# A change to a kernel

A Trainium2 kernel in raw Bass. Each change is traced through the code before it is run; then its result is given, and at the end why.

## The kernel

This version passes the check below. Parts that the changes do not touch are left out, as marked.

~~~python
from contextlib import ExitStack
import concourse.bass as bass
from concourse import mybir
F32 = mybir.dt.float32
BF16 = mybir.dt.bfloat16
I32 = mybir.dt.int32
ALU = mybir.AluOpType
ACT = mybir.ActivationFunctionType
P = 128
P_ASEM = 0.6
EPS = 1e-5
TOPK = 6
GROUPS = 8
TOPK_GROUPS = 4
RING = 4
# ... lines 16 to 18 left out
def gated_xattn_moe(nc, x, ctx, g_xattn, g_ffn, w_adj, b_adj, w_router, corr_bias, gate_w, up_w, down_w,
                    sh_gate_w, sh_up_w, sh_down_w, out):
    B, N, H = x.shape
    D = ctx.shape[2]
    E, _, M = gate_w.shape
    T = B * N
    J = T // P
    HALVES = N // P
    K = H // P
    M2 = M - P
    SH = sh_gate_w.shape[1] // M
# ... lines 30 to 42 stand in the diff
            return stack.enter_context(nc.sbuf_tensor(name, shape, dt))
        def bank(name):
            return stack.enter_context(nc.psum_tensor(name, [P, 512], F32))
        def sem(name):
            return stack.enter_context(nc.semaphore(name))
        rows_dram = nc.dram_tensor("rows_dram", [IDLE + P, ROW], F32, kind="Internal").ap()
        sums_dram = [nc.dram_tensor(f"sum{i}_dram", [T + P, H], F32, kind="Internal").ap() for i in range(SUMS)]
        wgu = sb("wgu", [P, E, K, 2 * M])
        wd0 = sb("wd0", [P, E, H])
        wd1 = sb("wd1", [M2, E, H])
        sgu = sb("sgu", [P, SH, K, 2 * M])
        sd0 = sb("sd0", [P, SH, H])
        sd1 = sb("sd1", [M2, SH, H])
        xs = sb("xs", [P, J, H])
        rows = sb("rows", [P, J, ROW])
        xn = rows[:, :, 0:H]
        comb = rows[:, :, H:H + E]
        xnT = sb("xnT", [P, K, T])
        ctxT = xnT[0:D, 0, :]
        ident = sb("ident", [P, P])
        before = sb("before", [P, P], BF16)
        ones = sb("ones", [P, P], BF16)
        pad_rows = sb("pad_rows", [P, ROW])
# ... lines 66 to 68 left out
        part_f = sb("part_f", [P, 1])
        wij = sb("wij", [D, 2])
        wj_wide = sb("wj_wide", [D, P])
        badj = sb("badj", [P, 1])
        gates = sb("gates", [P, 2])
        tg = sb("tg", [P, 2])
        kx = sb("kx", [P, 2])
        cb = sb("cb", [P, E])
        wr = sb("wr", [P, K, E])
# ... lines 78 to 83 stand in the diff
        sib = sb("sib", [P, J])
        scores = sb("scores", [P, J, E])
        gkey = sb("gkey", [P, J, GROUPS + 8 - TOPK_GROUPS])
        gmark = sb("gmark", [P, J, GROUPS + 8 - TOPK_GROUPS])
        best = sb("best", [P, J, 8])
        key = sb("key", [P, J, E + 8 - TOPK])
        mark = sb("mark", [P, J, E + 8 - TOPK])
        chosen = sb("chosen", [P, J, E])
        chosen_b = sb("chosen_b", [P, J, E], BF16)
# ... lines 93 to 100 left out
        tile_of = sb("tile_of", [P, 2])
        used = sb("used", [P, 1])
        tiles = sb("tiles", [2, P], I32)
        pad_at = sb("pad_at", [1, E], I32)
        idx = sb("idx", [P, RING], I32)
        wt = sb("wt", [P, RING])
        sg = sb("sg", [P, 2, M])
        h = sb("h", [P, 2, M])
        hT = sb("hT", [P, 2, 2, P])
        y = sb("y", [P, RING, H])
# ... lines 111 to 131 stand in the diff
        s_pool = sem("s_pool")
        s_table = sem("s_table")
# ... lines 134 to 140 stand in the diff
        s_gu, s_silu, s_h, s_hT, s_hTc, s_y, s_yc = (sem(n) for n in
            ("s_gu", "s_silu", "s_h", "s_hT", "s_hTc", "s_y", "s_yc"))
        s_xT, s_xTc, s_wt, s_idx = sem("s_xT"), sem("s_xTc"), sem("s_wt"), sem("s_idx")
# ... lines 144 to 150 stand in the diff
        block = stack.enter_context(nc.Block())
        def load_experts(eng, half):
            for e in range(half * FIRST, (half + 1) * FIRST, 4):
                for w, cols in ((gate_w, slice(0, M)), (up_w, slice(M, 2 * M))):
                    eng.dma_start(wgu[:, e:e + 4, :, cols].rearrange("p e k m -> p (e k) m"),
                                  w[e:e + 4].rearrange("e (k p) m -> p (e k) m", p=P)).then_inc(s_expw[half], 16)
                eng.dma_start(wd0[:, e:e + 4, :], down_w[e:e + 4, 0:P, :].rearrange("e p c -> p e c")).then_inc(s_expw[half], 16)
                eng.dma_start(wd1[:, e:e + 4, :], down_w[e:e + 4, P:M, :].rearrange("e p c -> p e c")).then_inc(s_expw[half], 16)
        @block.sync
        def _(sp):
# ... lines 161 to 167 stand in the diff
                sp.dma_start(sgu[:, s, :, 0:M], sh_gate_w[:, cols].rearrange("(k p) m -> p k m", p=P)).then_inc(s_shw, 16)
                sp.dma_start(sgu[:, s, :, M:2 * M], sh_up_w[:, cols].rearrange("(k p) m -> p k m", p=P)).then_inc(s_shw, 16)
                sp.dma_start(sd0[:, s, :], sh_down_w[s * M:s * M + P, :]).then_inc(s_shw, 16)
                sp.dma_start(sd1[:, s, :], sh_down_w[s * M + P:(s + 1) * M, :]).then_inc(s_shw, 16)
            load_experts(sp, 0)
            load_experts(sp, 1)
# ... lines 174 to 180 stand in the diff
            sp.wait_ge(s_pads, 16 * (E + 1))
            sp.wait_ge(s_scat, 16 * J * TOPK)
            sp.wait_ge(s_tiles, 1)
# ... lines 184 to 204 stand in the diff
                             xs[:, b * HALVES:(b + 1) * HALVES, :]).then_inc(s_out, 16)
            sp.wait_ge(s_out, 16 * B)
        @block.gpsimd
        def _(pool):
            made = [0]
            def chain(ins):
                made[0] += 1
                ins.then_inc(s_pool, 1)
                pool.wait_ge(s_pool, made[0])
            chain(pool.memset(ident[:, :], 0.0))
            pool.affine_select(out=ident[:, :], in_=ident[:, :], compare_op=ALU.not_equal, fill=1.0,
                               base=0, pattern=[[-1, P]], channel_multiplier=1).then_inc(s_const, 1)
            pool.memset(power[:, :], -0.5)
            pool.memset(ones[:, :], 1.0).then_inc(s_const, 1)
            chain(pool.memset(before[:, :], 0.0))
            chain(pool.affine_select(out=before[:, :], in_=before[:, :], compare_op=ALU.is_ge, fill=1.0,
                                     base=0, pattern=[[-1, P]], channel_multiplier=1))
            pool.iota(part_i[:, :], pattern=[[0, 1]], base=0, channel_multiplier=1)
            chain(pool.iota(region_i[:, :], pattern=[[REGION, E]], base=1, channel_multiplier=0))
            pool.tensor_copy(region[:, :], region_i[:, :])
            pool.tensor_copy(part_f[:, :], part_i[:, :])
            pool.iota(rows[:, :, H + E:ROW].bitcast(I32).rearrange("p j o -> p (j o)"), pattern=[[P, J]], base=0,
                      channel_multiplier=1).then_inc(s_const, 1)
# ... lines 228 to 239 stand in the diff
                    pool.indirect_dma_start(rows_dram[:, :], bass.IndirectOffsetOnAxis(ap=row_i[:, j, k:k + 1], axis=0),
                                            rows[:, j, :], None).then_inc(s_scat, 16)
# ... lines 242 to 252 stand in the diff
                pool.wait_ge(s_yc, t + (J + 1))
                pool.sem_inc(s_go, 1)
                pool.indirect_dma_start(sums_dram[s % SUMS][:, :], bass.IndirectOffsetOnAxis(ap=idx[:, s:s + 1], axis=0),
# ... lines 256 to 264 stand in the diff
                act.dma_start(wij[:, c:c + 1], w_adj[:, c * D:(c + 1) * D].rearrange("o d -> d o")).then_inc(s_small, 16)
# ... lines 266 to 273 stand in the diff
            for c in range(2):
                act.wait_ge(s_ctxT, c + 1)
# ... lines 276 to 303 stand in the diff
                                     ACT.Copy).then_inc(s_xTc, 1)
            def scale_y(t, s, reused, i):
                act.wait_ge(s_y, t + (J + 1))
                act.wait_ge(s_wt, t + 1)
                if reused:
# ... lines 309 to 330 stand in the diff
            pe.wait_ge(s_ctx, 16)
            for j in range(J):
# ... lines 333 to 349 stand in the diff
                        pe.wait_ge(s_xnTc, j - 3)
# ... lines 351 to 367 stand in the diff
                mine = chosen_b[:, b * GROUP:(b + 1) * GROUP, :]
                place = pos_banks[b][:, 0:GROUP * E]
                nc.tensor.matmul(place, before[:, :], mine.rearrange("p j e -> p (j e)"), start=True, stop=False)
                for j in range(b * GROUP):
                    nc.tensor.matmul(place.rearrange("p (j e) -> p j e", e=E), ones[:, :],
                                     chosen_b[:, j:j + 1, :].to_broadcast([P, GROUP, E]), start=False, stop=False)
                for d in range(1, GROUP):
                    ins = nc.tensor.matmul(pos_banks[b][:, d * E:GROUP * E], ones[:, :],
# ... lines 376 to 387 stand in the diff
                ins.then_inc(s_gu, 1)
            def turn_h(n, par):
                pe.wait_ge(s_h, n + 1)
# ... lines 391 to 413 stand in the diff
                    ins = nc.tensor.transpose(pX[par][:, k * P:(k + 1) * P], xg[:, s, k * P:(k + 1) * P], ident[:, :])
                ins.then_inc(s_xT, 1)
            def routed_gate_up(t, par, e):
                pe.wait_ge(s_xTc, t + 1)
                gate_up(None, par, lambda k: xT[:, par, k, :], lambda k: wgu[:, bass.ds(e, 1), k, :])
            pe.wait_ge(s_expw[0], 16 * FIRST)
# ... lines 420 to 451 stand in the diff
            V = nc.vector
            def link(ins):
# ... lines 454 to 496 stand in the diff
                    ins = V.max(best[:, j, :], keys[:, j, 0:n])
                link(ins)
                link(V.memset(best[:, js.start:js.stop, top:8], ABSENT))
                for j in js:
# ... lines 501 to 507 stand in the diff
                link(V.tensor_tensor(sfc[:, g, :], scores[:, g, :],
                                     cb[:, :].unsqueeze(1).to_broadcast([P, GROUP, E]), ALU.add))
                four = sfc[:, g, :].rearrange("p j (g e) -> p (j g) e", e=PER)
                a, c, d, f = (pair[:, i, g.start * GROUPS:g.stop * GROUPS] for i in range(4))
                V.tensor_tensor(a, four[:, :, 0], four[:, :, 1], ALU.max)
                V.tensor_tensor(c, four[:, :, 0], four[:, :, 1], ALU.min)
                V.tensor_tensor(d, four[:, :, 2], four[:, :, 3], ALU.max)
                link(V.tensor_tensor(f, four[:, :, 2], four[:, :, 3], ALU.min))
# ... lines 516 to 519 left out
                link(V.tensor_tensor(gkey[:, g, 0:GROUPS], a.rearrange("p (j g) -> p j g", g=GROUPS),
                                     c.rearrange("p (j g) -> p j g", g=GROUPS), ALU.add))
                choose(js, gmark, gkey, GROUPS, TOPK_GROUPS)
                link(V.tensor_scalar(gmark[:, g, 0:GROUPS], gmark[:, g, 0:GROUPS], CHOSEN, BARRED, ALU.is_lt, ALU.mult))
                for j in js:
                    ins = V.tensor_tensor(key[:, j, 0:E].rearrange("p (g e) -> p g e", e=PER),
                                          sfc[:, j, :].rearrange("p (g e) -> p g e", e=PER),
                                          gmark[:, j, 0:GROUPS].unsqueeze(2).to_broadcast([P, GROUPS, PER]), ALU.add)
                link(ins)
                choose(js, mark, key, E, TOPK)
                V.tensor_scalar(chosen_b[:, g, :], mark[:, g, 0:E], CHOSEN, None, ALU.is_equal).then_inc(s_chosen, 1)
# ... lines 531 to 536 stand in the diff
                link(V.tensor_tensor(mark[:, g, 0:E], mark[:, g, 0:E], chosen[:, g, :], ALU.mult))
                for j in js:
# ... lines 539 to 548 stand in the diff
            link(V.tensor_tensor_scan(tend[:, :], ntile[:, :], zero_e[:, :], 0.0, ALU.add, ALU.add))
            link(V.tensor_tensor(tbase[:, :], tend[:, :], ntile[:, :], ALU.subtract))
            link(V.tensor_scalar(past[:, :], tend[:, :], part_f[:, 0:1], None, ALU.is_le))
            link(V.tensor_scalar(cur[:, :], tbase[:, :], part_f[:, 0:1], None, ALU.is_le))
            link(V.tensor_tensor(cur[:, :], cur[:, :], past[:, :], ALU.subtract))
            link(V.reduce_sum(used[:, :], cur[:, :], axis=mybir.AxisListType.X))
            link(V.reduce_sum(tile_of[:, 0:1], past[:, :], axis=mybir.AxisListType.X))
            link(V.tensor_scalar(tile_of[:, 0:1], tile_of[:, 0:1], float(E - 1), None, ALU.min))
            link(V.scalar_tensor_tensor(tbase[:, :], tbase[:, :], -float(P), region[:, :], op0=ALU.mult, op1=ALU.add))
            link(V.tensor_tensor(cur[:, :], cur[:, :], tbase[:, :], ALU.mult))
            link(V.reduce_sum(tile_of[:, 1:2], cur[:, :], axis=mybir.AxisListType.X))
            link(V.tensor_scalar(part_f[:, :], part_f[:, :], float(P), -float(IDLE + 1), ALU.mult, ALU.add))
# ... lines 561 to 588 stand in the diff
                V.tensor_copy(wt[:, s:s + 1], xg[:, s, bass.ds(e + H, 1)]).then_inc(s_wt, 1)
# ... lines 590 to 620 stand in the diff
def kernel(**inputs):
    import numpy as _np
    import concourse.bacc as _bacc
    from concourse import mybir as _mybir
    from concourse.bass_utils import run_bass_kernel_spmd as _run
    nc = _bacc.Bacc("TRN2", target_bir_lowering=False, num_devices=1)
    arrays, args = {}, []
    for name in _INS:
# ... lines 629 to 631 left out
    for i, (shape, dtype) in enumerate(_OUTS):
# ... lines 633 to 638 left out
~~~

## The check

Each version is built for the chip and then run in the instruction-level simulator with its race detector on. The run must end, and the outputs must be finite and agree with the reference within bounds. A version can fail by a data race, a semaphore race, a deadlock, NaN or inf, wrong values, a read of memory that it has not written, or a refusal by the build. The simulator fills memory that was never written with NaN and refuses most reads of bytes that still belong to an earlier tile. The race detector takes semaphore waits and drains, with what follows from them, as order. Queue order serves between TensorE's matmuls and transposes, except in the row-tile case below; on another engine it does not order a compute instruction's write after an earlier compute instruction's read, whatever the distance. It also counts as data races, when nothing orders them, two engines on one PSUM bank and 32-partition quadrant, reads included; two matmuls from different row tiles of one tiling mode into one bank and quadrant; and two Pool instructions in which different Q7 cores both read or both write the same 16 partitions, the cores being counted from each operand's start partition. A wait on an engine's compute instruction covers its earlier compute instructions. Most reads of SBUF or PSUM bytes last written under another tensor's name are refused, padding included.

## Change 1, to the kernel above

~~~diff
--- before.py
+++ after.py
@@ -30,13 +30,15 @@
     PER = E // GROUPS
     PAIRS = T * TOPK
     TILES = (PAIRS - E) // P + E
-    TILES += -TILES % RING
+    FULL, REST = TILES // RING, TILES % RING
     ROW = H + E + 1
     REGION = T + P
     IDLE = E * REGION
     GROUP = J // B
-    SUMS = 4
+    SUMS = 2
     FIRST = E // 2
+    ACT_PADS = J
+    TABLE_TURN = 8
     UNITS = J * SH
     with ExitStack() as stack:
         def sb(name, shape, dt=F32):
@@ -78,6 +80,7 @@
         stats = sb("stats", [P, J, 6])
         mv = sb("mv", [P, J, 2])
         rstd = sb("rstd", [P, J])
+        rstd2 = sb("rstd2", [P, J])
         power = sb("power", [P, J])
         xa = sb("xa", [P, J])
         xc = sb("xc", [P, J])
@@ -111,21 +114,24 @@
         rows_flat = rows[:, :, :].rearrange("p j c -> p (j c)")
         xg = rows_flat[:, 0:RING * ROW].rearrange("p (s c) -> p s c", s=RING)
         xT = rows_flat[:, RING * ROW:RING * ROW + 2 * H].rearrange("p (s k t) -> p s k t", s=2, k=K)
-        wide = [xnT[:, :, :].rearrange("p k t -> p (k t)")] + [
-            wgu[:, a:a + 3, :, :].rearrange("p e k m -> p (e k m)")[:, 0:J * H] for a in (0, 3)]
-        sums = [rows_flat[:, 0:J * H].rearrange("p (j c) -> p j c", c=H)] + [w.rearrange("p (j c) -> p j c", c=H) for w in wide]
+        sums = [w.rearrange("p (j c) -> p j c", c=H) for w in
+                (rows_flat[:, 0:J * H], xnT[:, :, :].rearrange("p k t -> p (k t)"))]
         ctx_sb = y[:, 0:2, :].rearrange("p a (b d) -> p (a b) d", d=D)
         sig = y[:, 0:4, :]
         sfc = y[:, 0, :].rearrange("p (j e) -> p j e", e=E)
+        scoresT = hT[0:E, :, :, :].rearrange("p a k t -> p (a k t)")[:, 0:GROUP * P]
         pair = chosen[:, :, :].rearrange("p j e -> p (j e)").rearrange("p (a b) -> p a b", a=4)
         pX = [bank(f"pX{i}") for i in range(2)]
         pG = [bank(f"pG{i}") for i in range(2)]
         pH = [bank(f"pH{i}") for i in range(2)]
         pY = [bank(f"pY{i}") for i in range(2)]
-        xn_banks = [pX[0], pX[1], pY[0], pY[1]]
-        pos_banks = [pG[0], pG[1], pG[0], pG[1]]
-        count_bank, table_bank = pH[0], pH[1]
-        s_x, s_ctx, s_small, s_wr = sem("s_x"), sem("s_ctx"), sem("s_small"), sem("s_wr")
+        sj_banks = [pG[0], pG[1], pY[0], pY[1]]
+        xn_banks = [pX[0], pX[1], pG[0], pG[1]]
+        si_bank, logit_bank, score_bank = pH[0], pH[0], pH[1]
+        pos_banks = [pX[0], pX[1], pX[0], pX[1]]
+        count_bank, table_bank = pX[0], pX[1]
+        s_xin = [sem(f"s_xin{b}") for b in range(B)]
+        s_ctx, s_small, s_cb, s_wr = sem("s_ctx"), sem("s_small"), sem("s_cb"), sem("s_wr")
         s_shw, s_expw = sem("s_shw"), [sem("s_expw0"), sem("s_expw1")]
         s_const, s_clear = sem("s_const"), sem("s_clear")
         s_dve = sem("s_dve")
@@ -134,7 +140,8 @@
         s_tanh, s_ctxT, s_ctxTc, s_wide, s_sj, s_sib = (sem(n) for n in
             ("s_tanh", "s_ctxT", "s_ctxTc", "s_wide", "s_sj", "s_sib"))
         s_var, s_rstd, s_sig, s_x1 = sem("s_var"), sem("s_rstd"), sem("s_sig"), sem("s_x1")
-        s_xn, s_xnT, s_xnTc, s_logit, s_score = (sem(n) for n in ("s_xn", "s_xnT", "s_xnTc", "s_logit", "s_score"))
+        s_xn, s_xnT, s_xnTc, s_logit, s_scoreT, s_scored, s_score = (sem(n) for n in
+            ("s_xn", "s_xnT", "s_xnTc", "s_logit", "s_scoreT", "s_scored", "s_score"))
         s_chosen, s_pos, s_count, s_slot, s_tile_of, s_tableT, s_tiles, s_pad_at = (sem(n) for n in
             ("s_chosen", "s_pos", "s_count", "s_slot", "s_tile_of", "s_tableT", "s_tiles", "s_pad_at"))
         s_pads, s_scat = sem("s_pads"), sem("s_scat")
@@ -144,7 +151,7 @@
         s_go = sem("s_go")
         s_load = [sem(f"s_load{i}") for i in range(RING)]
         s_add = [sem(f"s_add{i}") for i in range(RING)]
-        s_sums = [sem(f"s_sums{b}") for b in range(B)]
+        s_sums = [[sem(f"s_sum{i}_{b}") for b in range(B)] for i in range(SUMS)]
         s_fin, s_out = sem("s_fin"), sem("s_out")
         x_rows = x.rearrange("b (h p) c -> p (b h) c", p=P)
         out_rows = out.rearrange("b (h p) c -> p (b h) c", p=P)
@@ -161,7 +168,7 @@
             sp.dma_start(ctx_sb, ctx.rearrange("b (h p) d -> p (b h) d", p=P)).then_inc(s_ctx, 16)
             for b in range(B):
                 sp.dma_start(xs[:, b * HALVES:(b + 1) * HALVES, :],
-                             x_rows[:, b * HALVES:(b + 1) * HALVES, :]).then_inc(s_x, 16)
+                             x_rows[:, b * HALVES:(b + 1) * HALVES, :]).then_inc(s_xin[b], 16)
             sp.dma_start(wr[:, :, :], w_router.rearrange("(k p) e -> p k e", p=P)).then_inc(s_wr, 16)
             for s in range(SH):
                 cols = slice(s * M, (s + 1) * M)
@@ -174,7 +181,7 @@
             sp.wait_ge(s_const, 4)
             sp.dma_start(rows_dram[IDLE:IDLE + P, :], pad_rows[:, :]).then_inc(s_pads, 16)
             sp.wait_ge(s_pad_at, 1)
-            with sp.Fori(0, E // 4) as q:
+            with sp.Fori(0, (E - ACT_PADS) // 4) as q:
                 for i in range(4):
                     at = sp.value_load(pad_at[0:1, bass.ds(q * 4 + i, 1)], min_val=0, max_val=IDLE - P)
                     sp.dma_start(rows_dram[bass.ds(at, P), :], pad_rows[:, :]).then_inc(s_pads, 16)
@@ -184,21 +191,26 @@
             def load(t, s):
                 at = sp.value_load(tiles[1:2, bass.ds(t, 1)], min_val=0, max_val=IDLE)
                 sp.dma_start(xg[:, s, :], rows_dram[bass.ds(at, P), :]).then_inc(s_load[s], 16)
+            def reload(i, s):
+                t = i * RING + s
+                sp.wait_ge(s_xT, t - (RING - 1))
+                sp.wait_ge(s_wt, t - (RING - 1))
+                sp.wait_ge(s_idx, t - (RING - 1))
+                load(t, s)
             for s in range(RING):
                 load(s, s)
-            with sp.Fori(1, TILES // RING) as i:
+            with sp.Fori(1, FULL) as i:
                 for s in range(RING):
-                    t = i * RING + s
-                    sp.wait_ge(s_xT, t - (RING - 1))
-                    sp.wait_ge(s_wt, t - (RING - 1))
-                    sp.wait_ge(s_idx, t - (RING - 1))
-                    load(t, s)
-            for s in range(RING):
-                sp.wait_ge(s_add[s], 16 * (TILES // RING))
-            for b in range(B):
-                js = slice(b * HALVES, (b + 1) * HALVES)
-                for i, into in enumerate(sums):
-                    sp.dma_start(into[:, js, :], sums_dram[i][0:T, :].rearrange("(j p) c -> p j c", p=P)[:, js, :]).then_inc(s_sums[b], 16)
+                    reload(i, s)
+            for s in range(REST):
+                reload(FULL, s)
+            for i in ((TILES - 2) % SUMS, (TILES - 1) % SUMS):
+                for s in range(i, RING, SUMS):
+                    sp.wait_ge(s_add[s], 16 * (FULL + (s < REST)))
+                for b in range(B):
+                    js = slice(b * HALVES, (b + 1) * HALVES)
+                    sp.dma_start(sums[i][:, js, :],
+                                 sums_dram[i][0:T, :].rearrange("(j p) c -> p j c", p=P)[:, js, :]).then_inc(s_sums[i][b], 16)
             for b in range(B):
                 sp.wait_ge(s_fin, b + 1)
                 sp.dma_start(out_rows[:, b * HALVES:(b + 1) * HALVES, :],
@@ -228,12 +240,15 @@
             chain(pool.memset(pad_rows[:, :], 0.0))
             chain(pool.iota(pad_rows[:, H + E:ROW].bitcast(I32), pattern=[[0, 1]], base=T, channel_multiplier=1))
             pool.sem_inc(s_const, 1)
+            pool.wait_ge(s_var, 1)
+            pool.tensor_tensor(out=rstd[:, :], in0=rstd[:, :], in1=power[:, :], op=ALU.pow).then_inc(s_rstd, 1)
+            for b in range(B):
+                g = slice(b * GROUP, (b + 1) * GROUP)
+                pool.wait_ge(s_var, b + 2)
+                pool.tensor_tensor(out=rstd2[:, g], in0=rstd2[:, g], in1=power[:, g], op=ALU.pow).then_inc(s_rstd, 1)
             for i in range(SUMS):
                 pool.dma_start(sums_dram[i].rearrange("(j p) c -> p j c", p=P),
                                pad_rows[:, 0:H].unsqueeze(1).to_broadcast([P, J + 1, H])).then_inc(s_clear, 16)
-            for n in range(2):
-                pool.wait_ge(s_var, n + 1)
-                pool.tensor_tensor(out=rstd[:, :], in0=rstd[:, :], in1=power[:, :], op=ALU.pow).then_inc(s_rstd, 1)
             for j in range(J):
                 pool.wait_ge(s_slot, j // GROUP + 1)
                 for k in range(TOPK):
@@ -242,11 +257,9 @@
             pool.wait_ge(s_clear, 16 * SUMS)
             def turn(i, s, first=False):
                 t = i * RING + s
-                if first:
-                    pool.wait_ge(s_load[s], 16)
-                else:
-                    pool.wait_ge(s_load[s], 16 * i + 16)
-                    pool.wait_ge(s_add[s], 16 * i)
+                pool.wait_ge(s_load[s], 16 * i + 16)
+                if not first or s >= SUMS:
+                    pool.wait_ge(s_add[(s - SUMS) % RING], 16 * i + (16 if s >= SUMS else 0))
                 pool.sem_inc(s_go, 1)
                 pool.tensor_copy(idx[:, s:s + 1], xg[:, s, H + E:ROW].bitcast(I32)).then_inc(s_idx, 1)
                 pool.wait_ge(s_idx, t + 1)
@@ -256,9 +269,11 @@
                                         y[:, s, :], None, compute_op=ALU.add).then_inc(s_add[s], 16)
             for s in range(RING):
                 turn(0, s, first=True)
-            with pool.Fori(1, TILES // RING) as i:
+            with pool.Fori(1, FULL) as i:
                 for s in range(RING):
                     turn(i, s)
+            for s in range(REST):
+                turn(FULL, s)
         @block.scalar
         def _(act):
             for c in range(2):
@@ -266,8 +281,8 @@
             act.dma_start(gates[:, 0:1], g_xattn.partition_broadcast(P)).then_inc(s_small, 16)
             act.dma_start(gates[:, 1:2], g_ffn.partition_broadcast(P)).then_inc(s_small, 16)
             act.dma_start(badj[:, :], b_adj.partition_broadcast(P)).then_inc(s_small, 16)
-            act.dma_start(cb[:, :], corr_bias.partition_broadcast(P)).then_inc(s_small, 16)
-            act.wait_ge(s_small, 96)
+            act.dma_start(cb[:, :], corr_bias.partition_broadcast(P)).then_inc(s_cb, 16)
+            act.wait_ge(s_small, 80)
             nc.scalar.activation(tg[:, :], gates[:, :], ACT.Sigmoid).then_inc(s_table, 1)
             act.wait_ge(s_table, 1)
             nc.scalar.activation(tg[:, :], gates[:, :], ACT.Tanh).then_inc(s_tanh, 1)
@@ -276,28 +291,35 @@
                 nc.scalar.activation(ctxT[:, c * 512:(c + 1) * 512], pX[c][0:D, :], ACT.Copy).then_inc(s_ctxTc, 1)
             act.wait_ge(s_sib, 1)
             for j in range(J):
-                b = j // HALVES
-                if j == 0:
-                    act.wait_ge(s_sj, B + 1)
+                nc.scalar.activation(xs[:, j, :], xs[:, j, :], ACT.Identity, scale=xa[:, j:j + 1],
+                                     bias=xc[:, j:j + 1]).then_inc(s_sig, 1)
+                if j % HALVES == 0:
+                    act.wait_ge(s_sj, j // HALVES + 2)
                 if j >= 4:
                     act.wait_ge(s_x1, j - 3)
-                nc.scalar.activation(sig[:, j % 4, :], pG[b // 2][:, (b % 2) * N:(b % 2 + 1) * N], ACT.Sigmoid,
+                nc.scalar.activation(sig[:, j % 4, :], sj_banks[j // HALVES][:, 0:N], ACT.Sigmoid,
                                      bias=sib[:, j:j + 1]).then_inc(s_sig, 1)
-            for j in range(0, J):
-                act.wait_ge(s_xnT, j + 1)
-                nc.scalar.activation(xnT[:, :, j * P:(j + 1) * P],
-                                     xn_banks[j % 4][:, 0:K * P].rearrange("p (k t) -> p k t", k=K),
-                                     ACT.Copy).then_inc(s_xnTc, 1)
-                if j % GROUP == GROUP - 1:
-                    b = j // GROUP
-                    act.wait_ge(s_logit, b + 1)
-                    nc.scalar.activation(scores[:, b * GROUP:(b + 1) * GROUP, :].rearrange("p j e -> p (j e)"),
-                                         pH[b % 2][:, 0:GROUP * E], ACT.Sigmoid).then_inc(s_score, 1)
+            for b in range(B):
+                for j in range(b * GROUP, (b + 1) * GROUP):
+                    act.wait_ge(s_xnT, j + 1)
+                    nc.scalar.activation(xnT[:, :, j * P:(j + 1) * P],
+                                         xn_banks[j % 4][:, 0:K * P].rearrange("p (k t) -> p k t", k=K),
+                                         ACT.Copy).then_inc(s_xnTc, 1)
+                act.wait_ge(s_logit, b + 1)
+                nc.scalar.activation(scoresT[:, :], logit_bank[0:E, 0:GROUP * P], ACT.Sigmoid).then_inc(s_scoreT, 1)
+                act.wait_ge(s_scored, b + 1)
+                nc.scalar.activation(scores[:, b * GROUP:(b + 1) * GROUP, :].rearrange("p j e -> p (j e)"),
+                                     score_bank[:, 0:GROUP * E], ACT.Copy).then_inc(s_score, 1)
             def silu(n, par):
                 act.wait_ge(s_gu, n + 1)
                 nc.scalar.activation(sg[:, par, :], pG[par][:, 0:M], ACT.Silu).then_inc(s_silu, 1)
             for n in range(UNITS):
                 silu(n, n % 2)
+                if n >= UNITS - ACT_PADS:
+                    e = E - UNITS + n
+                    act.wait_ge(s_pad_at, 1)
+                    at = act.value_load(pad_at[0:1, e:e + 1], min_val=0, max_val=IDLE - P)
+                    act.dma_start(rows_dram[bass.ds(at, P), :], pad_rows[:, :]).then_inc(s_pads, 16)
             def copy_xT(t, par):
                 act.wait_ge(s_xT, t + 1)
                 nc.scalar.activation(xT[:, par, :, :].rearrange("p k t -> p (k t)"), pX[par][:, 0:K * P],
@@ -309,22 +331,28 @@
                     act.wait_ge(s_add[s], i * 16)
                 nc.scalar.activation(y[:, s, :], pY[s % 2][:, 0:H], ACT.Copy, scale=wt[:, s:s + 1]).then_inc(s_yc, 1)
             copy_xT(0, 0)
+            copy_xT(1, 1)
             silu(UNITS, 0)
-            copy_xT(1, 1)
-            def turn(i, s, left, reused=True):
+            def turn(i, s, left=RING, first=False):
                 t = i * RING + s
+                if left > 2:
+                    copy_xT(t + 2, s % 2)
                 if left > 1:
                     silu(t + (UNITS + 1), (s + 1) % 2)
-                if left > 2:
-                    copy_xT(t + 2, s % 2)
-                scale_y(t, s, reused, i)
+                if s:
+                    scale_y(t - 1, s - 1, not first, i)
+                elif not first:
+                    scale_y(t - 1, RING - 1, i > 1 if isinstance(i, int) else True, i - 1)
             for s in range(RING):
-                turn(0, s, TILES, reused=False)
-            with act.Fori(1, TILES // RING - 1) as i:
+                turn(0, s, first=True)
+            for s in range(RING):
+                turn(1, s)
+            with act.Fori(2, FULL) as i:
                 for s in range(RING):
-                    turn(i, s, TILES)
-            for s in range(RING):
-                turn(TILES // RING - 1, s, RING - s)
+                    turn(i, s)
+            for s in range(REST):
+                turn(FULL, s, REST - s)
+            scale_y(TILES - 1, REST - 1, True, FULL)
         @block.tensor
         def _(pe):
             pe.wait_ge(s_const, 1)
@@ -333,17 +361,16 @@
                 ins = nc.tensor.transpose(pX[j // 4][0:D, (j % 4) * P:(j % 4 + 1) * P], ctx_sb[:, j, :], ident[:, :])
                 if j % 4 == 3:
                     ins.then_inc(s_ctxT, 1)
-            pe.wait_ge(s_small, 96)
+            pe.wait_ge(s_small, 80)
             pe.wait_ge(s_wide, 1)
             pe.wait_ge(s_ctxTc, 2)
             for j in range(J):
-                ins = nc.tensor.matmul(pH[0][:, j:j + 1], ctxT[:, j * P:(j + 1) * P], wij[:, 0:1], start=True, stop=True)
+                ins = nc.tensor.matmul(si_bank[:, j:j + 1], ctxT[:, j * P:(j + 1) * P], wij[:, 0:1], start=True, stop=True)
             ins.then_inc(s_sj, 1)
             for b in range(B):
-                nc.tensor.matmul(pG[b // 2][:, (b % 2) * N:(b % 2 + 1) * N], wj_wide[:, :],
+                nc.tensor.matmul(sj_banks[b][:, 0:N], wj_wide[:, :],
                                  ctxT[:, b * N:(b + 1) * N], start=True, stop=True).then_inc(s_sj, 1)
-            pe.wait_ge(s_wr, 16)
-            for b in range(B):
+            def router(b):
                 for j in range(b * GROUP, (b + 1) * GROUP):
                     pe.wait_ge(s_xn, j + 1)
                     if j >= 4:
@@ -351,17 +378,18 @@
                     for k in range(K):
                         ins = nc.tensor.transpose(xn_banks[j % 4][:, k * P:(k + 1) * P], xn[:, j, k * P:(k + 1) * P], ident[:, :])
                     ins.then_inc(s_xnT, 1)
+                pe.wait_ge(s_xnTc, (b + 1) * GROUP)
+                for k in range(K):
+                    ins = nc.tensor.matmul(logit_bank[0:E, 0:GROUP * P], wr[:, k, :],
+                                           xnT[:, k, b * GROUP * P:(b + 1) * GROUP * P], start=(k == 0), stop=(k == K - 1))
+                ins.then_inc(s_logit, 1)
+                pe.wait_ge(s_scoreT, b + 1)
+                if b:
+                    pe.wait_ge(s_score, b)
                 for g in range(GROUP):
-                    j = b * GROUP + g
-                    pe.wait_ge(s_xnTc, j + 1)
-                    if b >= 2:
-                        pe.wait_ge(s_score, b - 1)
-                    for k in range(K):
-                        ins = nc.tensor.matmul(pH[b % 2][:, g * E:(g + 1) * E], xnT[:, k, j * P:(j + 1) * P], wr[:, k, :],
-                                               start=(k == 0), stop=(k == K - 1))
-                ins.then_inc(s_logit, 1)
-            pe.wait_ge(s_const, 3)
-            for b in range(B):
+                    ins = nc.tensor.transpose(score_bank[:, g * E:(g + 1) * E], scoresT[:, g * P:(g + 1) * P], ident[0:E, 0:E])
+                ins.then_inc(s_scored, 1)
+            def places(b):
                 pe.wait_ge(s_chosen, b + 1)
                 if b >= 2:
                     pe.wait_ge(s_slot, b - 1)
@@ -376,12 +404,6 @@
                                            mine[:, 0:GROUP - d, :].rearrange("p j e -> p (j e)"),
                                            start=False, stop=(d == GROUP - 1))
                 ins.then_inc(s_pos, 1)
-            for j in range(J):
-                ins = nc.tensor.matmul(count_bank[:, 0:E], ones[:, :], chosen_b[:, j, :], start=(j == 0), stop=(j == J - 1))
-            ins.then_inc(s_count, 1)
-            pe.wait_ge(s_tile_of, 1)
-            nc.tensor.transpose(table_bank[0:2, 0:P], tile_of[:, :], ident[:, :]).then_inc(s_tableT, 1)
-            pe.wait_ge(s_tiles, 1)
             def gate_up(n, par, left, w):
                 for k in range(K):
                     ins = nc.tensor.matmul(pG[par][:, 0:2 * M], left(k), w(k), start=(k == 0), stop=(k == K - 1))
@@ -391,23 +413,47 @@
                 nc.tensor.transpose(pH[par][:, 0:P], h[:, par, 0:P], ident[:, :])
                 nc.tensor.transpose(pH[par][0:M2, P:2 * P], h[:, par, P:M], ident[:, :]).then_inc(s_hT, 1)
             def down(n, par, bank, w0, w1, start, stop):
-                pe.wait_ge(s_hTc, n + 1)
                 nc.tensor.matmul(bank[:, 0:H], hT[:, par, 0, :], w0, start=start, stop=False)
                 ins = nc.tensor.matmul(bank[:, 0:H], hT[0:M2, par, 1, :], w1, start=False, stop=stop)
                 if stop:
                     ins.then_inc(s_y, 1)
-            pe.wait_ge(s_shw, 16 * 4 * SH)
             def shared_gate_up(n):
                 gate_up(n, n % 2, lambda k: xnT[:, k, (n // SH) * P:(n // SH + 1) * P], lambda k: sgu[:, n % SH, k, :])
-            shared_gate_up(0)
-            for n in range(UNITS):
-                turn_h(n, n % 2)
-                if n + 1 < UNITS:
-                    shared_gate_up(n + 1)
+            def shared_down(n):
                 j, part = n // SH, n % SH
                 if part == 0 and j >= 2:
                     pe.wait_ge(s_yc, j - 1)
                 down(n, n % 2, pY[j % 2], sd0[:, part, :], sd1[:, part, :], part == 0, part == SH - 1)
+            def shared_turn(n):
+                if n + 1 < UNITS:
+                    shared_gate_up(n + 1)
+                turn_h(n, n % 2)
+                if n:
+                    shared_down(n - 1)
+            pe.wait_ge(s_wr, 16)
+            for b in range(B - 1):
+                router(b)
+            pe.wait_ge(s_const, 3)
+            places(0)
+            router(B - 1)
+            pe.wait_ge(s_shw, 16 * 4 * SH)
+            shared_gate_up(0)
+            for b in range(1, B):
+                shared_turn(b - 1)
+                places(b)
+            pe.wait_ge(s_slot, B - 1)
+            for j in range(J):
+                ins = nc.tensor.matmul(count_bank[:, 0:E], ones[:, :], chosen_b[:, j, :], start=(j == 0), stop=(j == J - 1))
+            ins.then_inc(s_count, 1)
+            for n in range(B - 1, TABLE_TURN):
+                shared_turn(n)
+            pe.wait_ge(s_tile_of, 1)
+            nc.tensor.transpose(table_bank[0:2, 0:P], tile_of[:, :], ident[:, :]).then_inc(s_tableT, 1)
+            for n in range(TABLE_TURN, UNITS):
+                shared_turn(n)
+            pe.wait_ge(s_hTc, UNITS)
+            shared_down(UNITS - 1)
+            pe.wait_ge(s_tiles, 1)
             def transpose_x(s, rounds, par):
                 pe.wait_ge(s_load[s], 16 * rounds)
                 for k in range(K):
@@ -420,32 +466,39 @@
             def look_up(t):
                 return pe.value_load(tiles[0:1, bass.ds(t, 1)], min_val=0, max_val=E - 1)
             transpose_x(0, 1, 0)
-            e_now = look_up(0)
-            routed_gate_up(0, 0, e_now)
             transpose_x(1, 1, 1)
-            def turn(i, s, left, e):
-                t = i * RING + s
-                turn_h(t + UNITS, s % 2)
-                e_next = None
-                if left > 1:
-                    e_next = look_up(t + 1)
-                    routed_gate_up(t + 1, (s + 1) % 2, e_next)
-                if left > 2:
-                    transpose_x((s + 2) % RING, i + (1 if s + 2 < RING else 2), s % 2)
-                pe.wait_ge(s_yc, t + (J - 1))
-                down(t + UNITS, s % 2, pY[s % 2], wd0[:, bass.ds(e, 1), :], wd1[:, bass.ds(e, 1), :], True, True)
-                return e_next
+            e_first = look_up(0)
+            routed_gate_up(0, 0, e_first)
+            def routed_down(t, par, e):
+                down(t + UNITS, par, pY[par], wd0[:, bass.ds(e, 1), :], wd1[:, bass.ds(e, 1), :], True, True)
+            def iteration(i, first=False, tiles=RING):
+                before_e = None if first else look_up(i * RING - 1)
+                e = look_up(i * RING)
+                for s in range(tiles):
+                    left = tiles - s if tiles < RING else RING
+                    t = i * RING + s
+                    e_next = None
+                    if left > 2:
+                        transpose_x((s + 2) % RING, i + (1 if s + 2 < RING else 2), s % 2)
+                    if left > 1:
+                        e_next = look_up(t + 1)
+                        routed_gate_up(t + 1, (s + 1) % 2, e_next)
+                    turn_h(t + UNITS, s % 2)
+                    if before_e is not None:
+                        routed_down(t - 1, (s + 1) % 2, before_e)
+                    before_e, e = e, e_next
+                return before_e
             early = (FIRST - 1) // RING
-            def iteration(i, last):
-                e = look_up(i * RING)
-                for s in range(RING):
-                    e = turn(i, s, RING - s if last else TILES, e)
-            with pe.Fori(0, early) as i:
-                iteration(i, False)
+            iteration(0, first=True)
+            with pe.Fori(1, early) as i:
+                iteration(i)
             pe.wait_ge(s_expw[1], 16 * FIRST)
-            with pe.Fori(early, TILES // RING - 1) as i:
-                iteration(i, False)
-            iteration(TILES // RING - 1, True)
+            with pe.Fori(early, FULL) as i:
+                iteration(i)
+            e_last = iteration(FULL, tiles=REST)
+            pe.wait_ge(s_hTc, TILES + UNITS)
+            pe.wait_ge(s_yc, TILES - 2 + J)
+            routed_down(TILES - 1, (REST - 1) % 2, e_last)
         @block.vector
         def _(dve):
             made = [0]
@@ -454,43 +507,52 @@
                 made[0] += 1
                 ins.then_inc(s_dve, 1)
                 dve.wait_ge(s_dve, made[0])
-            dve.wait_ge(s_small, 96)
+            dve.wait_ge(s_small, 80)
             V.tensor_copy(wj_wide[:, :], wij[:, 1:2].to_broadcast([D, P])).then_inc(s_wide, 1)
             V.memset(gkey[:, :, :], ABSENT)
             V.memset(key[:, :, :], ABSENT)
             V.memset(zero_e[:, :], 0.0)
+            for j in range(J):
+                if j % HALVES == 0:
+                    dve.wait_ge(s_xin[j // HALVES], 16)
+                ins = V.bn_stats(stats[:, j, :], xs[:, j, :])
+            link(ins)
+            for j in range(J):
+                ins = V.bn_aggr(mv[:, j, :], stats[:, j, :])
+            link(ins)
+            V.tensor_scalar(rstd[:, :], mv[:, :, 1], EPS, None, ALU.add).then_inc(s_var, 1)
             dve.wait_ge(s_tanh, 1)
             V.tensor_scalar(kx[:, 0:1], tg[:, 0:1], 1.0 - P_ASEM, None, ALU.mult)
             link(V.tensor_scalar(kx[:, 1:2], tg[:, 0:1], P_ASEM, None, ALU.mult))
-            def norm_stats(n):
-                for j in range(J):
-                    if n == 0 and j % HALVES == 0:
-                        dve.wait_ge(s_x, 16 * B)
-                    ins = V.bn_stats(stats[:, j, :], xs[:, j, :])
-                link(ins)
-                for j in range(J):
-                    ins = V.bn_aggr(mv[:, j, :], stats[:, j, :])
-                link(ins)
-                V.tensor_scalar(rstd[:, :], mv[:, :, 1], EPS, None, ALU.add).then_inc(s_var, 1)
-                dve.wait_ge(s_rstd, n + 1)
-            norm_stats(0)
+            dve.wait_ge(s_rstd, 1)
             link(V.tensor_scalar(xa[:, :], rstd[:, :], kx[:, 0:1], None, ALU.mult))
             link(V.scalar_tensor_tensor(xc[:, :], mv[:, :, 0], -1.0, xa[:, :], op0=ALU.mult, op1=ALU.mult))
             link(V.tensor_scalar(xa[:, :], xa[:, :], 1.0, None, ALU.add))
             dve.wait_ge(s_sj, 1)
-            V.tensor_scalar(sib[:, :], pH[0][:, 0:J], badj[:, 0:1], None, ALU.add).then_inc(s_sib, 1)
-            for j in range(J):
-                ins = V.tensor_scalar(xs[:, j, :], xs[:, j, :], xa[:, j:j + 1], xc[:, j:j + 1], ALU.mult, ALU.add)
-            link(ins)
-            for j in range(J):
-                dve.wait_ge(s_sig, j + 1)
-                V.scalar_tensor_tensor(xs[:, j, :], sig[:, j % 4, :], kx[:, 1:2], xs[:, j, :],
-                                       op0=ALU.mult, op1=ALU.add).then_inc(s_x1, 1)
-            dve.wait_ge(s_x1, J)
-            norm_stats(1)
-            for j in range(J):
-                V.tensor_scalar(xn[:, j, :], xs[:, j, :], mv[:, j, 0:1], rstd[:, j:j + 1],
-                                ALU.subtract, ALU.mult).then_inc(s_xn, 1)
+            V.tensor_scalar(sib[:, :], si_bank[:, 0:J], badj[:, 0:1], None, ALU.add).then_inc(s_sib, 1)
+            def norm_group(b):
+                dve.wait_ge(s_rstd, b + 2)
+                for j in range(b * GROUP, (b + 1) * GROUP):
+                    V.tensor_scalar(xn[:, j, :], xs[:, j, :], mv[:, j, 0:1], rstd2[:, j:j + 1],
+                                    ALU.subtract, ALU.mult).then_inc(s_xn, 1)
+            for b in range(B):
+                js = range(b * GROUP, (b + 1) * GROUP)
+                for j in js:
+                    dve.wait_ge(s_sig, 2 * j + 2)
+                    ins = V.scalar_tensor_tensor(xs[:, j, :], sig[:, j % 4, :], kx[:, 1:2], xs[:, j, :],
+                                                 op0=ALU.mult, op1=ALU.add).then_inc(s_x1, 1)
+                dve.wait_ge(s_x1, js.stop)
+                for j in js:
+                    ins = V.bn_stats(stats[:, j, :], xs[:, j, :])
+                link(ins)
+                for j in js:
+                    ins = V.bn_aggr(mv[:, j, :], stats[:, j, :])
+                link(ins)
+                V.tensor_scalar(rstd2[:, js.start:js.stop], mv[:, js.start:js.stop, 1], EPS, None, ALU.add).then_inc(s_var, 1)
+                if b:
+                    norm_group(b - 1)
+            norm_group(B - 1)
+            dve.wait_ge(s_cb, 16)
             dve.wait_ge(s_const, 4)
             def choose(js, marks, keys, n, top):
                 for j in js:
@@ -501,7 +563,7 @@
                     ins = V.match_replace(out=marks[:, j, :], in_to_replace=best[:, j, :], in_values=keys[:, j, :],
                                           imm_value=CHOSEN)
                 link(ins)
-            for b in range(B):
+            def choose_experts(b):
                 js = range(b * GROUP, (b + 1) * GROUP)
                 g = slice(js.start, js.stop)
                 dve.wait_ge(s_score, b + 1)
@@ -531,6 +593,9 @@
                 link(V.tensor_scalar(chosen[:, g, :], mark[:, g, 0:E], CHOSEN, None, ALU.is_equal))
                 V.scalar_tensor_tensor(comb[:, g, :], scores[:, g, :], tg[:, 1:2], chosen[:, g, :],
                                        op0=ALU.mult, op1=ALU.mult)
+            def choose_rows(b):
+                js = range(b * GROUP, (b + 1) * GROUP)
+                g = slice(js.start, js.stop)
                 dve.wait_ge(s_pos, b + 1)
                 link(V.tensor_tensor(mark[:, g, 0:E], pos_banks[b][:, 0:GROUP * E].rearrange("p (j e) -> p j e", e=E),
                                      region[:, :].unsqueeze(1).to_broadcast([P, GROUP, E]), ALU.add))
@@ -539,10 +604,37 @@
                     ins = V.max(best[:, j, :], mark[:, j, 0:E])
                 link(ins)
                 V.tensor_scalar(row_i[:, g, :], best[:, g, :], -1.0, None, ALU.add).then_inc(s_slot, 1)
+            def gate(n, par):
+                dve.wait_ge(s_silu, n + 1)
+                V.tensor_tensor(h[:, par, :], sg[:, par, :], pG[par][:, M:2 * M], ALU.mult).then_inc(s_h, 1)
+            def copy_hT(n, par):
+                dve.wait_ge(s_hT, n + 1)
+                V.tensor_copy(hT[:, par, 0, :], pH[par][:, 0:P])
+                V.tensor_copy(hT[0:M2, par, 1, :], pH[par][0:M2, P:2 * P]).then_inc(s_hTc, 1)
+            def shared_out(j):
+                dve.wait_ge(s_y, j + 1)
+                V.scalar_tensor_tensor(xs[:, j, :], pY[j % 2][:, 0:H], tg[:, 1:2], xs[:, j, :],
+                                       op0=ALU.mult, op1=ALU.add).then_inc(s_yc, 1)
+            def shared_turn(n):
+                copy_hT(n, n % 2)
+                if n + 1 < UNITS:
+                    gate(n + 1, (n + 1) % 2)
+                if n >= SH + 1 and (n - 1) % SH == 0:
+                    shared_out((n - 1) // SH - 1)
+            choose_experts(0)
+            choose_rows(0)
+            gate(0, 0)
+            for b in range(1, B):
+                choose_experts(b)
+                shared_turn(b - 1)
+                choose_rows(b)
+            dve.wait_ge(s_const, 4)
             dve.wait_ge(s_count, 1)
             link(V.tensor_copy(ntile[:, :], count_bank[:, 0:E]))
             V.scalar_tensor_tensor(pad_at[0:1, :], ntile[0:1, :], -1.0, region[0:1, :],
                                    op0=ALU.add, op1=ALU.add).then_inc(s_pad_at, 1)
+            for n in range(B - 1, TABLE_TURN - 1):
+                shared_turn(n)
             link(V.tensor_scalar(cnt_i[:, 0, :], ntile[:, :], float(P - 1), None, ALU.add))
             link(V.tensor_scalar(cnt_i[:, 1, :], cnt_i[:, 0, :], P.bit_length() - 1, None, ALU.logical_shift_right))
             link(V.tensor_scalar(ntile[:, :], cnt_i[:, 1, :], 1.0, None, ALU.max))
@@ -561,28 +653,14 @@
             link(V.scalar_tensor_tensor(tile_of[:, 1:2], used[:, :], part_f[:, 0:1], tile_of[:, 1:2],
                                         op0=ALU.mult, op1=ALU.add))
             V.tensor_scalar(tile_of[:, 1:2], tile_of[:, 1:2], float(IDLE), None, ALU.add).then_inc(s_tile_of, 1)
+            for n in range(TABLE_TURN - 1, TABLE_TURN + 1):
+                shared_turn(n)
             dve.wait_ge(s_tableT, 1)
             V.tensor_copy(tiles[:, :], table_bank[0:2, 0:P]).then_inc(s_tiles, 1)
             dve.wait_ge(s_tiles, 1)
-            def gate(n, par):
-                dve.wait_ge(s_silu, n + 1)
-                V.tensor_tensor(h[:, par, :], sg[:, par, :], pG[par][:, M:2 * M], ALU.mult).then_inc(s_h, 1)
-            def copy_hT(n, par):
-                dve.wait_ge(s_hT, n + 1)
-                V.tensor_copy(hT[:, par, 0, :], pH[par][:, 0:P])
-                V.tensor_copy(hT[0:M2, par, 1, :], pH[par][0:M2, P:2 * P]).then_inc(s_hTc, 1)
-            gate(0, 0)
-            for n in range(UNITS):
-                if n + 1 < UNITS:
-                    gate(n + 1, (n + 1) % 2)
-                if n >= 2:
-                    dve.wait_ge(s_y, n // SH - 1 if n % SH == 0 else (n - 1) // SH)
-                copy_hT(n, n % 2)
-                if n % SH == SH - 1:
-                    j = n // SH
-                    dve.wait_ge(s_y, j + 1)
-                    V.scalar_tensor_tensor(xs[:, j, :], pY[j % 2][:, 0:H], tg[:, 1:2], xs[:, j, :],
-                                           op0=ALU.mult, op1=ALU.add).then_inc(s_yc, 1)
+            for n in range(TABLE_TURN + 1, UNITS):
+                shared_turn(n)
+            shared_out(J - 1)
             def copy_weight(t, s, rounds):
                 e = dve.value_load(tiles[0:1, bass.ds(t, 1)], min_val=0, max_val=E - 1)
                 dve.wait_ge(s_load[s], 16 * rounds)
@@ -590,31 +668,29 @@
             copy_weight(0, 0, 1)
             gate(UNITS, 0)
             copy_weight(1, 1, 1)
-            def turn(i, s, left, first=False):
+            def turn(i, s, left=RING):
                 t = i * RING + s
-                if not first or s >= 2:
-                    dve.wait_ge(s_y, t + (J - 1))
                 copy_hT(t + UNITS, s % 2)
                 if left > 1:
                     gate(t + (UNITS + 1), (s + 1) % 2)
                 if left > 2:
-                    if not first or s >= 2:
-                        dve.wait_ge(s_yc, t + (J - 1))
                     copy_weight(t + 2, (s + 2) % RING, i + (1 if s + 2 < RING else 2))
             for s in range(RING):
-                turn(0, s, TILES, first=True)
-            with dve.Fori(1, TILES // RING - 1) as i:
+                turn(0, s)
+            with dve.Fori(1, FULL) as i:
                 for s in range(RING):
-                    turn(i, s, TILES)
-            for s in range(RING):
-                turn(TILES // RING - 1, s, RING - s)
-            for b in range(B):
-                js = slice(b * HALVES, (b + 1) * HALVES)
-                dve.wait_ge(s_sums[b], 16 * RING)
-                V.tensor_tensor(sums[0][:, js, :], sums[0][:, js, :], sums[1][:, js, :], ALU.add)
-                link(V.tensor_tensor(sums[2][:, js, :], sums[2][:, js, :], sums[3][:, js, :], ALU.add))
-                link(V.tensor_tensor(xs[:, js, :], xs[:, js, :], sums[0][:, js, :], ALU.add))
-                V.tensor_tensor(xs[:, js, :], xs[:, js, :], sums[2][:, js, :], ALU.add).then_inc(s_fin, 1)
+                    turn(i, s)
+            for s in range(REST):
+                turn(FULL, s, REST - s)
+            for n, i in enumerate(((TILES - 2) % SUMS, (TILES - 1) % SUMS)):
+                for b in range(B):
+                    js = slice(b * HALVES, (b + 1) * HALVES)
+                    dve.wait_ge(s_sums[i][b], 16)
+                    ins = V.tensor_tensor(xs[:, js, :], xs[:, js, :], sums[i][:, js, :], ALU.add)
+                    if n:
+                        ins.then_inc(s_fin, 1)
+                if n == 0:
+                    link(ins)
 _INS = ['x', 'ctx_512', 'g_xattn', 'g_ffn', 'L0_xattn_W', 'L0_xattn_b', 'L0_ffn_w_router', 'L0_ffn_corr_bias',
         'L0_ffn_gate_w', 'L0_ffn_up_w', 'L0_ffn_down_w', 'L0_ffn_sh_gate_w', 'L0_ffn_sh_up_w', 'L0_ffn_sh_down_w']
 _OUTS = [((4, 256, 256), 'float32')]
~~~

### Trace

1. Hunks in order.
- Constants: TILES is no longer rounded up. With T=1024, J=8, E=32, GROUP=2 and B=4, TILES = 6112//128+32 = 79, so FULL=19 and REST=3. SUMS is 2, ACT_PADS is 8, TABLE_TURN is 8. SH is taken as 2, so UNITS=16.
- SBUF: `rstd2` is new; `scoresT` aliases `hT`; `sums` aliases `rows_flat` and `xnT`.
- Banks and semaphores: `sj_banks`, `xn_banks`, `pos_banks`, count and table banks move; `s_xin`, `s_cb`, `s_scoreT`, `s_scored` and `s_sums[i][b]` are added.
- SP: 24 pads, a reload tail, new final loads.
- Pool: three-part pow, a two-deep accumulate chain.
- ACT: Identity on `xs`, transposed router scores, 8 pads, `scale_y` one tile late.
- PE: `router`/`places`/`shared_turn` interleaved, down one tile late, `s_hTc` and `s_yc` waits removed.
- DVE: norms by group, split expert choice, `s_y`/`s_yc` waits removed, two final sums.

2. Norms. DVE waits `s_xin[b]`, computes stats, raises `s_var` 1; Pool's pow gives `s_rstd` 1. `power` was set before several chained Pool waits. ACT rewrites `xs[:, j]` after `s_sib`, which follows all bn_stats reads and the linked `xa` and `xc`. Does DVE see both ACT results? For j=0 it waits `s_sig` 2 (Identity 1, Sigmoid 2), for j=7 it waits 16. `sig` slot j%4 is reused under `s_x1` j-3. Group b raises `s_var` b+2, Pool answers `s_rstd` b+2, and `norm_group(b)` waits exactly that. `stats` and `mv` rewrites follow links. `s_small` 80 is five DMAs; `cb` has its own wait. The counts agree.

3. Router banks. j=2 transposes into `pG[0]`, where sj of batch 0 stood. The wait is `s_xn` 3, given by `norm_group(1)`, called after DVE waited `s_sig` up to 2*5+2=12; sigmoids 0 to 5 are finished, so pG[0] and pG[1] are free. `pH[0]` held `si_bank`, read by DVE before any `s_xn`. The next logit matmul follows `s_scoreT`; the next score transpose follows `s_score` b. `scoresT` is rewritten only after `s_scored`. The logits have shape [32, 256], and transposes with `ident[0:E, 0:E]` give [128, 32] per g, the layout that `scores` needs. All these transposes use the same 32-row tile, and `pH[1]` is next written by `turn_h(1)` after an `s_h` that follows ACT's last score copy.

4. Does `places(0)` before `router(3)` collide in pX? Router(3) uses j=6,7, so `xn_banks[2]` and `[3]`, which are pG. Router(2) used pX[0], pX[1] and waited `s_xnTc` 6. places(2) and (3) wait `s_slot` 1 and 2; the count into pX[0] waits `s_slot` 3, covering choose_rows(2); the table in pX[1] waits `s_tile_of`, after choose_rows(3).

5. Does the interleave stall? PE reaches places(0) needing `s_chosen` 1; DVE needs `s_score` 1, already served by router(0). Router(3) then needs only `s_xn` 8, given earlier. PE shared_turn(0) needs gate(0); DVE's gate(0) needs silu(0), which follows score 4. At the table, PE has issued turns 3 to 7; turn_h(7) needs gate(7), in DVE's shared_turn(6), before the table arithmetic. DVE's shared_turn(7) needs turn_h(7) and gate_up(8), both already issued; shared_turn(8) comes after `s_tile_of`. ACT's `s_pad_at` wait at n=8 follows the count, which precedes gate_up(8). No cycle.

6. `down` lost `s_hTc`. shared_down(n-1) comes after `turn_h(n)`, which waits `s_h` n+1; DVE's gate(n) stands after copy_hT(n-1) in `shared_turn(n-1)`, so the wait covers it. The last has `pe.wait_ge(s_hTc, UNITS)`. For the reverse hazard, copy_hT(n) waits `s_hT` n+1, and PE issued down(n-2) before turn_h(n); the Trainium skill states that matmuls complete in program order on TensorE. pH reuse: gate(n) follows copy_hT(n-2). pG: gate_up(n+1) follows turn_h(n-1), hence gate(n-1). `pY`: down(4) waits `s_yc` 1, shared_out(0) being in DVE's turn 3.

7. Routed `pY` lost its `s_yc` wait. routed_down(t-1) overwrites the bank read by scale_y(t-3). turn_h(t) waits `s_h`, which needs silu for tile t; ACT issues that in turn t-1, after turn t-2's scale_y(t-3). A wait on silu covers the earlier ACT read. At t=1 and 2 the old readers are shared_out(6) and (7), before any routed gate on DVE. The last down waits `s_yc` 79-2+8=85, which is scale_y(76), the last pY[0] reader.

8. `wt` lost its wait too. copy_weight(t+2) overwrites the slot read by scale_y(t-2). In the same DVE turn gate(t+1) waits silu for t+1, issued in ACT turn t, after turn t-1's scale_y(t-2). Closed; `left > 2` implies that gate ran.

9. xT, pX and xg. copy_xT(t+2) waits transpose(t+2), issued after gate_up(t). The pX write follows gate_up(t)'s `s_xTc` wait. reload(t+2) needs `s_idx` t-1, reached after Pool's tile t-3 saw scale_y(t-3), which needs down(t-3), issued in PE step t-2. No cycle with step t.

10. Accumulation. Tile t shares `sums_dram` with t-2: s=2 waits `s_add[0]` 16i+16, s=0 waits `s_add[2]` 16i. idx slot reuse is covered by turn t-2. y reuse: round 1, s=0 calls scale_y(3, 3, False, 0), correctly a first use; round 2 waits 16 on slot 3. Tail: t=76, 77, 78, then scale_y(78, 2, True, 19) waits 304. PE carries e: slot 0 reads tile 75 by `look_up`, and e_last is tile 78, parity 0. Early iterations 0 to 2 reach gate_up(12), whose expert is at most 12, within the first half.

11. Final sums. i = 77%2 = 1 first: `s_add[1]` 320, `s_add[3]` 304; then i=0: `s_add[0]` and `s_add[2]` 320. sums[1] overwrites xnT, whose readers ended with the shared units; sums[0] overwrites xg and xT, whose last use (t=78) precedes add 78. DVE adds each after its own `s_sums[i][b]`, with a link between the passes.

12. Pads. SP writes experts 0 to 23, ACT e = 16+n for n=8..15, which is 24 to 31; with the idle pad that is 33 DMAs, matching `16 * (E + 1)`. `pad_rows` is safe for ACT because DVE waited `s_const` 4 before `s_pad_at`. `s_yc` has two incrementers, but scale_y(0) waits `s_wt` 1, after shared_out(7).

13. `pair` lies over `chosen` across batches: choose_experts(1) writes flat 16 to 31, inside batch 0's marks. choose_rows(0) has used them, with links, before choose_experts(1) begins, and every later b keeps that order.

14. Forecast: a pass. The riskiest access is routed_down's write to `pY` without a direct wait, closed by `scale_y` of tile t-3 standing before the silu that `pe.wait_ge(s_h, n + 1)` depends on.

Verdict before the run: it passes the check (chance of passing: 85 in 100).

### Result

The version passed the check.

## Why change 1 passed

A near version failed with a data race:

~~~text
PsumBankConflict: PSUM bank conflict (core 0): PE WRITE(pY0) and the earlier Activation READ(pY0) both use PSUM bank 6, partitions 0-31, and nothing orders them: the earlier instruction is Activation instruction #301 and engine PE is only synchronized with Activation instructions through #300.
Prior Instruction I-1129 : ACT Activation wait:S[s_add0]>=304 out=[dt.float32@y_set:[[1024, 128], [1, 256]]] in=[dt.float32@pY0_set:[[512, 128], [1, 256]], 0, dt.float32@wt_set:[[4, 128], [1, 1]], 0] func=ActivationFunctionType.Copy  update:S[s_yc]++1
[cut]
~~~

From that version to this one:

~~~diff
--- before.py
+++ after.py
@@ -498,4 +498,5 @@
             e_last = iteration(FULL, tiles=REST)
             pe.wait_ge(s_hTc, TILES + UNITS)
+            pe.wait_ge(s_yc, TILES - 2 + J)
             routed_down(TILES - 1, (REST - 1) % 2, e_last)
         @block.vector
~~~

The easiest place to break is the last write into `pY[0]`. Inside the loop, `routed_down(t - 1, ...)` follows `turn_h` of tile t. Its `pe.wait_ge(s_h, n + 1)` depends on the gate and silu of tile t. ACT issues that silu in turn t-1, after `scale_y(t-3)`, the previous reader of that bank. A wait on an engine's compute instruction covers its earlier compute instructions (the rule given with the check).

The tail has no further silu. Before `routed_down(78)`, the newest ACT work covered through `s_h` is silu 78. ACT issues `scale_y(76)` after it, and that reads `pY[0]`. `pe.wait_ge(s_hTc, TILES + UNITS)` orders DVE's copy but adds nothing about that read.

`pe.wait_ge(s_yc, TILES - 2 + J)` closes it: 79 - 2 + 8 = 85, being eight from `shared_out` and 77 from tiles 0 to 76.

The near version lacks only this line. Its message gives PE WRITE(pY0) against an Activation Copy of pY0 with `S[s_add0]>=304`. 304 is 16 × 19, so the read is `scale_y(76)`. PE was synchronized only through #300, one short of #301.

The deciding rule, one PSUM bank and quadrant for one engine at a time, comes from the message and from the Trainium skill's PSUM page.

The trace in hindsight. Step 7 decided it: it traced the silu cover inside the loop and found that the last down has its own wait of 85 on `s_yc`, satisfied by `scale_y(76)`. The near run confirms that this wait is needed.

False in step 7: "the last pY[0] reader". `scale_y(78)` also reads `pY[0]`, after the write; `scale_y(76)` is the last reader before it.

False in step 1: "a three-part pow". Pool does five: one on `rstd` and four on `rstd2`.

Too narrow in step 5: "needs only `s_xn` 8". `router(3)` also waits for ACT through `s_xnTc`, `s_scoreT` and `s_score`; ACT gives these without waiting for DVE's choice of experts, so the finding of no cycle stands.

Step 14's silu argument covers the loop's writes, not the last one, which rests on step 7's wait.

SH = 2 was an assumption, since the shape of `sh_gate_w` is not printed. The pass settles the stall questions of steps 5 and 9 in the simulator only; a chip run is not run.

To carry over. When a pipelined change drops a direct PSUM wait because another engine's later instruction implies it, recheck the drained last tile: where the implying instruction does not exist there and no other wait covers the earlier read, its bank reuse needs its own wait with a recounted value.
